# Order of the ScalarE work at the end of the first layer's run-sum, update and normalise pipeline

A Trainium2 kernel in raw Bass, reviewed for correctness before it was run.

## The reference

~~~python
import numpy as np
import jax
import jax.numpy as jnp
def _softmax(x, axis=-1):
    return jax.nn.softmax(x, axis=axis)
def _gelu(x):
    return jax.nn.gelu(x, approximate=True)
def _silu(x):
    return jax.nn.silu(x)
def _sigmoid(x):
    return jax.nn.sigmoid(x)
def _layernorm(x, axis=-1, eps=1e-05):
    m = jnp.mean(x, axis=axis, keepdims=True)
    v = jnp.var(x, axis=axis, keepdims=True)
    return (x - m) / jnp.sqrt(v + eps)
def _scatter_add(tgt, idx, src, axis=0):
    return tgt.at[idx].add(src)
def _segment_sum(src, seg, n):
    return jax.ops.segment_sum(src, seg, n)
kernel_name = 'mk_gnn_resnorm_d2_gnn_r64_d3580a'
def setup_inputs(seed: int=0):
    np.random.seed(seed)
    _w = jnp.asarray
    def _rec_inputs():
        import jax
        import jax.numpy as jnp
        _gk = jax.random.key(seed)
        x = -0.000202 + 1 * jax.random.normal(jax.random.fold_in(_gk, 1), (50000, 128), jnp.float32)
        src = jax.random.randint(jax.random.fold_in(_gk, 2), (25000,), 0, 50000, jnp.int32)
        dst = jax.random.randint(jax.random.fold_in(_gk, 3), (25000,), 0, 50000, jnp.int32)
        _o = jnp.argsort(dst, stable=True)
        src = src[_o]
        dst = dst[_o]
        edge_attr3_4x1 = jax.random.uniform(jax.random.fold_in(_gk, 12), (25000, 4, 1), jnp.float32, 0.0, 1)
        edge_attr_70 = 0.000111316 + 1.00009 * jax.random.normal(jax.random.fold_in(_gk, 13), (25000, 70), jnp.float32)
        return (x, src, dst, edge_attr3_4x1, edge_attr_70)
    x, src, dst, edge_attr3_4x1, edge_attr_70 = _rec_inputs()
    def _L0_gnn_setup():
        import jax, jax.numpy as jnp
        import numpy as np
        N_NODES = 50000
        IN_C = 128
        OUT_C = 128
        EDGE_F = 65
        N_EDGES = 12500
        EDGE_ATTR_COLS = 70
        key = jax.random.key(seed)
        ks = jax.random.split(key, 10)
        fcat = 3 * IN_C + EDGE_F
        sc = lambda d: 1.0 / np.sqrt(d)
        return {'x': jax.random.normal(ks[0], (N_NODES, IN_C), dtype=jnp.float32), 'edge_index': jax.random.randint(ks[1], (2, N_EDGES), 0, N_NODES, dtype=jnp.int32), 'edge_attr': jax.random.normal(ks[2], (N_EDGES, EDGE_ATTR_COLS), dtype=jnp.float32), 'Wf': jax.random.normal(ks[3], (fcat, IN_C), dtype=jnp.float32) * sc(fcat), 'bf': jnp.zeros((IN_C,), dtype=jnp.float32), 'Wq': jax.random.normal(ks[4], (IN_C, IN_C), dtype=jnp.float32) * sc(IN_C), 'Wk': jax.random.normal(ks[5], (IN_C, IN_C), dtype=jnp.float32) * sc(IN_C), 'Wa': jax.random.normal(ks[6], (IN_C, 1), dtype=jnp.float32) * sc(IN_C), 'Wu': jax.random.normal(ks[7], (IN_C, OUT_C), dtype=jnp.float32) * sc(IN_C), 'bu': jnp.zeros((OUT_C,), dtype=jnp.float32)}
    _L0_gnn_all = _L0_gnn_setup()
    _L0_gnn_in = {k: v for k, v in _L0_gnn_all.items() if k in ('Wf', 'bf', 'Wq', 'Wk', 'Wa', 'Wu', 'bu')}
    del _L0_gnn_all
    def _L1_gnn_setup():
        import jax, jax.numpy as jnp
        import numpy as np
        N_NODES = 50000
        N_EDGES = 12500
        N_HEADS = 4
        FEAT = 128
        key = jax.random.key(seed)
        k1, k2, k3, k4 = jax.random.split(key, 4)
        h = jax.random.normal(k1, (N_NODES, FEAT), dtype=jnp.float32)
        e = jax.random.uniform(k2, (N_EDGES, N_HEADS, 1), dtype=jnp.float32)
        src = jax.random.randint(k3, (N_EDGES,), 0, N_NODES, dtype=jnp.int64)
        dst = jax.random.randint(k4, (N_EDGES,), 0, N_NODES, dtype=jnp.int64)
        return {'h': h, 'e': e, 'src': src, 'dst': dst}
    _L1_gnn_all = _L1_gnn_setup()
    _L1_gnn_in = {k: v for k, v in _L1_gnn_all.items() if k in ()}
    del _L1_gnn_all
    return {'x': x, 'src': src, 'dst': dst, 'edge_attr3_4x1': edge_attr3_4x1, 'edge_attr_70': edge_attr_70, 'L0_gnn_Wf': _L0_gnn_in['Wf'], 'L0_gnn_bf': _L0_gnn_in['bf'], 'L0_gnn_Wq': _L0_gnn_in['Wq'], 'L0_gnn_Wk': _L0_gnn_in['Wk'], 'L0_gnn_Wa': _L0_gnn_in['Wa'], 'L0_gnn_Wu': _L0_gnn_in['Wu'], 'L0_gnn_bu': _L0_gnn_in['bu']}
def reference(x, src, dst, edge_attr3_4x1, edge_attr_70, L0_gnn_Wf, L0_gnn_bf, L0_gnn_Wq, L0_gnn_Wk, L0_gnn_Wa, L0_gnn_Wu, L0_gnn_bu):
    import jax
    import jax.numpy as jnp
    def _L0_gnn_ref(x, edge_index, edge_attr, Wf, bf, Wq, Wk, Wa, Wu, bu):
        import jax, jax.numpy as jnp
        import numpy as np
        N_NODES = 50000
        IN_C = 128
        OUT_C = 128
        EDGE_F = 65
        N_EDGES = 12500
        EDGE_ATTR_COLS = 70
        src = edge_index[0]
        tgt = edge_index[1]
        ni = x[src]
        nj = x[tgt]
        mask = (edge_attr[:, 0:1] < 8).astype(x.dtype)
        fcat = jnp.concatenate([ni, nj, ni - nj, edge_attr[:, :EDGE_F]], axis=1)
        f = jax.nn.elu(fcat @ Wf + bf) * mask
        scale = IN_C ** (-0.5)
        q = ni @ Wq
        k = f @ Wk
        a = jnp.tanh(q * k * scale @ Wa)
        numerator = jnp.exp(a)
        a_sum = jax.ops.segment_sum(a, src, num_segments=N_NODES)
        denominator = jnp.exp(a_sum)[src]
        s = numerator / denominator
        z = s * f
        aggr = jax.ops.segment_sum(z, src, num_segments=N_NODES)
        return (x + aggr) @ Wu + bu
    def _L1_gnn_ref(h, e, src, dst):
        import jax, jax.numpy as jnp
        import numpy as np
        N_NODES = 50000
        N_EDGES = 12500
        N_HEADS = 4
        FEAT = 128
        N = h.shape[0]
        H = e.shape[-2]
        x = h.reshape(N, H, -1)
        src2 = jnp.concatenate([src, dst])
        dst2 = jnp.concatenate([dst, src])
        e2 = jnp.concatenate([e, e], axis=0)
        e_sum = jax.ops.segment_sum(e2, dst2, num_segments=N)
        e2 = e2 / e_sum[dst2]
        gamma = 0.0
        loop = jnp.arange(N, dtype=src.dtype)
        src3 = jnp.concatenate([src2, loop])
        dst3 = jnp.concatenate([dst2, loop])
        e3 = jnp.concatenate([e2, jnp.full((N, H, 1), gamma, dtype=e.dtype)], axis=0)
        e3 = jnp.where((src3 == dst3)[:, None, None], gamma, e3)
        def f(y):
            return jax.ops.segment_sum(y[src3] * e3, dst3, num_segments=N)
        dt = jnp.asarray(1.0, dtype=h.dtype)
        k1 = f(x)
        k2 = f(x + dt * k1 / 3)
        k3 = f(x + dt * (k2 - k1 / 3))
        k4 = f(x + dt * (k1 - k2 + k3))
        y = x + dt * 0.125 * (k1 + 3 * (k2 + k3) + k4)
        return y.reshape(N, -1)
    edge_index = jnp.stack([src, dst])
    x = _layernorm(x + _L0_gnn_ref(x, edge_index, edge_attr_70, L0_gnn_Wf, L0_gnn_bf, L0_gnn_Wq, L0_gnn_Wk, L0_gnn_Wa, L0_gnn_Wu, L0_gnn_bu), axis=-1)
    x = _layernorm(x + _L1_gnn_ref(x, edge_attr3_4x1, src, dst), axis=-1)
    return x
_drawn_inputs = setup_inputs
def setup_inputs(seed=0):
    import zlib
    import numpy as np
    out = dict(_drawn_inputs(seed))
    spreads = {'L0_gnn_bf': (0.0, 0.1), 'L0_gnn_bu': (0.0, 0.1)}
    factors = {'L0_gnn_Wq': 3.77, 'L0_gnn_Wk': 3.805, 'L0_gnn_Wa': 3.708}
    for name, (base, spread) in spreads.items():
        noise = np.random.default_rng([zlib.crc32(name.encode()), seed]).standard_normal(out[name].shape)
        drawn = base * np.exp(spread * noise) if base else spread * noise
        out[name] = jnp.asarray(drawn.astype(out[name].dtype))
    for name, factor in factors.items():
        out[name] = (out[name] * factor).astype(out[name].dtype)
    return out
~~~

## The kernel before

This version deadlocked:

~~~text
DeadlockException: Deadlock detected!
simulate(): machine quiescent with 46 timeline(s) still parked — deadlock:
  core 0 I-15723: parked on SemWait { wait: SyncWait { sync_type: semaphore, id: 179, ant_name: Some("s_mv"), wait_mode: sem_ge_imm, wait_value: Some(48), wait_reg: None }, receive_overhead_ns: 8 }
  core 0 I-15725: parked on DeviceAcquire { device: Engine { engine: Activation, component: WAIT_STAGE }, role: OTHER, parts: DeviceParts { mask: 65535, mode: 0 } }
  core 0 I-15728: parked on DeviceAcquire { device: Engine { engine: Activation, component: WAIT_STAGE }, role: OTHER, parts: DeviceParts { mask: 65535, mode: 0 } }
  core 0 I-20876: parked on SemWait { wait: SyncWait { sync_type: semaphore, id: 171, ant_name: Some("s_dec"), wait_mode: sem_ge_imm, wait_value: Some(50), wait_reg: None }, receive_overhead_ns: 7 }
  core 0 I-20877: parked on DeviceAcquire { device: Engine { engine: DVE, component: WAIT_STAGE }, role: OTHER, parts: DeviceParts { mask: 65535, mode: 0 } }
  core 0 I-20878: parked on DeviceAcquire { device: Engine { engine: DVE, component: WAIT_STAGE }, role: OTHER, parts: DeviceParts { mask: 65535, mode: 0 } }
  core 0 I-20879: parked on DeviceAcquire { device: Engine { engine: DVE, component: WAIT_STAGE }, role: OTHER, parts: DeviceParts { mask: 65535, mode: 0 } }
  core 0 I-20881: parked on DeviceAcquire { device: Engine { engine: DVE, component: WAIT_STAGE }, role: OTHER, parts: DeviceParts { mask: 65535, mode: 0 } }
[cut]
~~~

Parts that the change does not touch are left out, as marked.

~~~python
from contextlib import ExitStack
import struct
import concourse.bass as bass
from concourse import mybir
F32 = mybir.dt.float32
I32 = mybir.dt.int32
ALU = mybir.AluOpType
ACT = mybir.ActivationFunctionType
N = 50000
E = 25000
D = 128
H = 4
HF = D // H
EF = 65
AF = 70
EPS = 1e-5
Q = 4
ST = Q * 128
NS = -(-E // ST)
LASTP = (E - (NS - 1) * ST) // Q
LP0 = LASTP // 16 * 16
assert LASTP * Q == E - (NS - 1) * ST
W = 264
FZ, FA, FE, FX = 1, 129, 130, 134
FAR = W - 1
NPT = 6
C = 392
M = 128 * C
B = 8
NB = C // B
SN = 512
EP, EC = 125, 200
MID = (N - 1) / 2
BIAS = 255.5
PAD_ID = 2 * E
PAD = struct.unpack("f", struct.pack("I", int(N - MID + BIAS) << 16 | PAD_ID))[0]
FAR_OFF = float(1 << 20)
FLIPS = {k: 2 if k == 9 else 1 for k in range(1, 17)}
EARLY = [(k, j) for k in range(1, 10) for j in range(k - 1, -1, -1)]
PER_STEP = 9
TURN0 = len(EARLY) // PER_STEP
TURNS = 14
SORT_STEPS = TURN0 + TURNS
AHEAD = 3
DECODE = SORT_STEPS - AHEAD
SORT2 = DECODE + 3
SPREAD = SORT2 + SORT_STEPS
LATE = SPREAD + 2
FAR_STEPS = 8
DR = 3
DC = N // 128 // DR
DMAIN = DC * DR * 128
DREST = N - DMAIN
DSLOTS = 44
def sort_before(k):
    return 1 + sum(FLIPS[i] + 2 * i + (2 if i >= 10 else 0) for i in range(1, k))
SORTED = sort_before(17)
# ... lines 58 to 65 left out
def build(nc, x, src, dst, e_in, Wf, bf, Wa, Wu, bu, x_t, ea_t, ea_0, wqk_in, out):
    rows_e = nc.dram_tensor("rows_e", (2 * E + 8, W), F32).ap()
    pairs = rows_e[0:2 * E, :].rearrange("(e r) w -> e (r w)", r=2)
    sorted_d = nc.dram_tensor("sorted_d", (128 * SN,), F32).ap()
    far_d = nc.dram_tensor("far_d", (128 * SN,), F32).ap()
    x1s = nc.dram_tensor("x1s", (M, D), F32).ap()
    da_d = nc.dram_tensor("da_d", (M, D + 1), F32).ap()
    res_d = nc.dram_tensor("res_d", (M, D), F32).ap()
    u = [nc.dram_tensor(f"u{i}", (M, D), F32).ap() for i in range(3)]
    total = [nc.dram_tensor(f"total{i}", (M, D), F32).ap() for i in range(2)]
    with ExitStack() as ctx:
        def sb(name, shape, dt=F32, stage=None):
            return (stage or ctx).enter_context(nc.sbuf_tensor(name, shape, dt))
        def sem(name):
            return ctx.enter_context(nc.semaphore(name))
        psum = ctx.enter_context(nc.psum_tensor("psum", [128, 4096], F32))
# ... lines 82 to 168 left out
        attr_in = [sem(f"inputs_in{i}") for i in range(4)]
        put_out = [sem(f"tile_out{i}") for i in range(NPT)]
        (turned, turned_sb, mm_done, mask_set, neg_set, ex_set, act_set, logit_set, masked_set, att_set,
         exp_set, msg_w_set, z_set) = (
# ... lines 173 to 184 left out
        with nc.Block(no_gpsimd_drain=True) as block:
            @block.sync
            def _(sp):
# ... lines 188 to 219 left out
                for s in range(NS):
# ... lines 221 to 224 left out
                    if s == NS - 1:
                        sp.dma_start(to[0:LP0], held_rows[0:LP0]).then_inc(put_out[i], 16)
                        sp.dma_start(to[LP0:LASTP], held_rows[LP0:LASTP]).then_inc(put_out[i], 16)
                    else:
                        sp.dma_start(to, held_rows).then_inc(put_out[i], 16)
                    if s + 4 < NS:
                        attr_load(s + 4)
# ... lines 232 to 249 left out
                    if 0 <= k < LATE // FAR_STEPS:
                        for n in range(NPT):
                            last = (k + 1) * FAR_STEPS - 1
                            sp.wait_ge(put_out[(last - n) % NPT], ((last - n) // NPT + 1) * 16)
                        e0, hw = k * FAR_STEPS * ST, SN // 2
                        two = far_pair[:, :].rearrange("p (c w) -> p c w", w=2)
                        sp.dma_start(pairs[e0:e0 + FAR_STEPS * ST, FAR:FAR + 2].rearrange("(p c) w -> p c w", c=hw),
                                     two[e0 // hw:e0 // hw + FAR_STEPS * ST // hw]).then_inc(far_out, 16)
                for i in range(NPT):
                    sp.wait_ge(put_out[i], put_count(i))
                sp.wait_ge(far_out, 16 + LATE // FAR_STEPS * 16)
                sp.wait_ge(pad_out, 16)
                sp.wait_ge(u_in, 16 * (1 + B))
            @block.gpsimd
            def _(g):
# ... lines 265 to 267 left out
                for s in range(NS):
# ... lines 269 to 280 left out
                    else:
                        g.wait_ge(put_out[i], (s // NPT) * 16)
                    for r in range(2):
                        for j in range(Q):
# ... lines 285 to 291 left out
            def _(pe):
# ... lines 293 to 312 left out
                for s in range(NS):
# ... lines 314 to 327 left out
                    t.then_inc(mm_done, 1)
                    for n, first in ((0, -AHEAD), (1, SORT2)):
                        if first + TURN0 <= s < first + SORT_STEPS:
                            turn(n, s - first - TURN0)
                    if s == DECODE + 1:
                        pe.wait_ge(dec_set, 7)
# ... lines 334 to 338 left out
            def _(act):
# ... lines 340 to 352 left out
                def messages(s):
# ... lines 354 to 359 left out
                    for j in range(Q):
                        act.activation(pt[i][:, j, 0, FZ:FZ + D], act_f[par][:, j * 128:(j + 1) * 128], ACT.Identity,
                                       bias=w_neg[par][:, j:j + 1], scale=w_msg[par][:, j:j + 1])
                    if s >= LATE:
                        if s == LATE:
# ... lines 365 to 377 left out
                def attention(s):
# ... lines 379 to 381 left out
                    if s >= 1:
                        act.wait_ge(msg_w_set, s)
                    act.activation(exp_att[:, :], pt[s % NPT][:, :, 0, FA], ACT.Exp).then_inc(exp_set, 1)
                for s in range(NS):
                    par = s % 2
# ... lines 387 to 391 left out
                    if s >= 1:
                        act.wait_ge(ex_set, s)
                    act.activation(neg[:, :].rearrange("p (j f) -> p j f", j=Q), b_h[par], ACT.Relu, scale=-1.0).then_inc(neg_set, 1)
                    act.wait_ge(neg_set, s + 1)
                    if s >= 1:
                        act.wait_ge(act_set, s)
                    act.activation(ex[:, :], neg[:, :], ACT.Exp, scale=-1.0).then_inc(ex_set, 1)
                    for n, first in ((0, -AHEAD), (1, SORT2)):
                        if first + TURN0 <= s < first + SORT_STEPS:
                            copy_sorted(n, s - first - TURN0)
                attention(NS - 1)
                messages(NS - 1)
            @block.vector
            def _(v):
# ... lines 406 to 600 left out
                for s in range(NS):
# ... lines 602 to 616 left out
                        v.scalar_tensor_tensor(junk[:, j, :], act_f[par][:, c], -1.0, b_t[par][:, j, :], ALU.add, ALU.mult,
                                               accum_out=logit[:, j:j + 1]).then_inc(logit_set, 1)
                    v.wait_ge(logit_set, (s + 1) * Q)
                    if s == 0:
                        v.wait_ge(mask_set, 1)
                    if s >= 1:
                        v.wait_ge(att_set, s)
                    v.tensor_tensor(masked[:, :], logit[:, :], mask[:, s, :], ALU.mult).then_inc(masked_set, 1)
                    sorts = [(n, first) for n, first in ((0, -AHEAD), (1, SORT2)) if max(first, 0) <= s < first + SORT_STEPS]
                    for n, first in sorts:
                        sort_some(n, s - first, s)
                    if s == DECODE + 1:
                        chains()
                    if s == DECODE + 2:
                        end_rows()
                    if s == SPREAD:
                        far_ends()
                    if not sorts:
                        message_weights(s)
                    if s == DECODE:
                        decode()
        held.close()
        z_psum = [psum[:, i * 1024:(i + 1) * 1024] for i in range(2)]
        turned_psum = psum[:, 2048:3072]
        new_psum = psum[:, 3072:4096]
        carried_psum = psum[:, 512:512 + D + 1]
        wt = psum[:, 1024:1024 + (C - B) * H].rearrange("p (c h) -> p c h", h=H)
        wt_rest = sb("wt_rest", [128, B, H])
        inv = sb("inv", [128, C, H])
        cont_in = sb("cont_in", [128, C])
        inv_first = sb("inv_first", [128, H])
        cross_sum = sb("cross_sum", [128, D])
        far_row = sb("far_row", [128, C], I32)
        out_idx = sb("out_idx", [128, C], I32)
        fix_idx = sb("fix_idx", [128, 1], I32)
        goes_on = [sb(f"goes_on{i}", [128, B * D]) for i in range(2)]
        last_z = sb("last_z", [128, D + 1])
        cross = sb("cross", [128, D])
        rows_g = sb("rows_g", [128, D + 1])
        x_a = sb("x_a", [128, D])
        res1 = sb("res1", [128, D])
        new1 = sb("new1", [128, D])
        stats = sb("stats", [128, B, 6])
        stats1 = sb("fix_stats", [128, 6])
        mv1 = sb("fix_mv", [128, 2])
        log_v1, rstd1, shift1 = (sb(n, [128, 1]) for n in ("fix_log_v", "fix_rstd", "fix_shift"))
        mv = [sb(f"mv{i}", [128, B, 2]) for i in range(3)]
        log_v = [sb(f"log_v{i}", [128, B]) for i in range(2)]
        rstd = [sb(f"rstd{i}", [128, B]) for i in range(3)]
        shift = [sb(f"shift{i}", [128, B]) for i in range(3)]
        res = [sb(f"new_res{i}", [128, B, D]) for i in range(3)]
        normed = [sb(f"normed{i}", [128, B, D]) for i in range(3)]
        edge_s = sb("edge_s", [128, C, H])
        e_sum = sb("e_sum", [128, H, C])
        stage = ctx.enter_context(ExitStack())
        NG = 5
        gs = [sb(f"gs{i}", [128, B, W], F32, stage) for i in range(NG)]
        da = [sb(f"da{i}", [128, B, D + 1], F32, stage) for i in range(3)]
        xa_t = [sb(f"rows_t{i}", [128, B * 128], F32, stage) for i in range(2)]
        a_run = sb("a_run", [128, C], F32, stage)
        far_f = sb("far_f", [128, C], F32, stage)
        differ = sb("differ", [128, C], F32, stage)
        skip = sb("skip", [128, C], F32, stage)
        skip1 = sb("skip1", [128, 1], F32, stage)
        e_last = sb("e_last", [128, H], F32, stage)
        e_carry = sb("e_carry", [128, H], F32, stage)
        decay1 = sb("decay1", [128, 1], F32, stage)
        x_a0 = sb("x_a0", [128, D], F32, stage)
        xa_t1 = sb("xa_t1", [128, 128], F32, stage)
        tail_junk = sb("tail_junk", [128, H, C], F32, stage)
        NP = NB + 1
        def wide(b):
            return B if b < NB - 1 else B // 2
        def first(b):
            return min(b * B, C - B) if b < NB else C - B // 2
        def halves(b):
            return sum(wide(k) // 4 for k in range(b + 1))
        def rows_landed(b):
            return (len(range(b % NG, NS, NPT)) * Q * 2 + times(b, NG) * B - (B - wide(b))) * 16
        def da_stored(b):
            return put_count(b % 3) + times(b, 3) * 16
        x1_out = [sem(f"s_x1_out{i}") for i in range(3)]
        (s_on, s_copied, s_first, s_run, s_last, s_a, s_dec, s_far, s_da, s_turned, s_turned_sb, s_mm, s_res,
         s_stat, s_mv, s_log, s_rstd, s_shift, s_normed) = (
             sem("s_" + n) for n in ("on", "copied", "first", "run", "last", "a", "dec", "far", "da", "turned",
                                     "turned_sb", "mm", "res", "stat", "mv", "log", "rstd", "shift", "normed"))
        f_carried, f_rows, f_dec, f_sum, f_turned, f_turned_sb, f_mm, f_norm, f_new, f_out, f_log = (
            sem("f_" + n) for n in ("carried", "rows", "dec", "sum", "turned", "turned_sb", "mm", "norm", "new", "out",
                                    "log"))
        cont_set, wt_set, last_done, far_row_set, idx_set, wu_i_set = (
            sem("n_" + n) for n in ("cont_set", "wt_set", "last_done", "far_row_set", "idx_set", "wu_i_set"))
        def times(b, n):
            return b // n + 1
        def sorted_rows(t, b, w=D):
            return t[0:M, :].rearrange("(p c) f -> p c f", c=C)[:, first(b):first(b) + wide(b), 0:w]
        def z_view(b):
            return z_psum[b % 2][:, 0:D * wide(b)].rearrange("p (f j) -> p f j", j=wide(b))
        def own_sync(sp):
            for b in range(NP + 2):
                if b < NP:
                    sp.wait_ge(s_da, b + 1)
                    sp.dma_start(sorted_rows(da_d, b, D + 1), da[b % 3][:, 0:wide(b), :]).then_inc(put_out[b % 3], 16)
                if b >= 2:
                    k = b - 2
                    sp.wait_ge(s_normed, k + 1)
                    sp.dma_start(sorted_rows(x1s, k), normed[k % 3][:, 0:wide(k), :]).then_inc(x1_out[k % 3], 16)
        def own_gpsimd(g):
            for b in range(NP):
                if b >= NG:
                    g.wait_ge(s_res, b - NG + 1)
                for j in range(wide(b)):
                    c = first(b) + j
                    g.indirect_dma_start(gs[b % NG][:, j, :], None, rows_e[:, :], bass.IndirectOffsetOnAxis(
                        ap=edge_id[:, c:c + 1], axis=0)).then_inc(x_in[b % NG], 16)
            for i in range(3):
                g.wait_ge(put_out[(NP - 1 - i) % 3], da_stored(NP - 1 - i))
            g.indirect_dma_start(rows_g[:, :], None, da_d[:, :], bass.IndirectOffsetOnAxis(
                ap=first_idx[:, 0:1], axis=0)).then_inc(f_rows, 16)
            for i in range(3):
                g.wait_ge(x1_out[(NP - 1 - i) % 3], times(NP - 1 - i, 3) * 16)
            g.wait_ge(f_new, 1)
            g.indirect_dma_start(x1s[:, :], bass.IndirectOffsetOnAxis(ap=first_idx[:, 0:1], axis=0),
                                 new1[:, :], None).then_inc(f_out, 16)
            g.wait_ge(f_out, 16)
        def own_tensor(pe):
            def update(b):
                if b >= 1:
                    pe.wait_ge(s_res, b)
                for i in range(wide(b) // 4):
                    pe.matmul(new_psum[:, i * 512:(i + 1) * 512], first_row[:, :],
                              bu8[:, 0:4, :].rearrange("p j f -> p (j f)"), start=True, stop=False)
                pe.wait_ge(s_turned_sb, halves(b))
                for j in range(wide(b)):
                    t = pe.matmul(new_psum[:, j * D:(j + 1) * D], xa_t[b % 2][:, j * 128:(j + 1) * 128], wu[:, :],
                                  start=False, stop=(j % 4 == 3))
                t.then_inc(s_mm, 1)
            for b in range(NP):
                if b == NP - 2:
                    pe.wait_ge(s_last, NP + 1)
                    pe.matmul(carried_psum, chain[:, :], last_z[:, :], start=True, stop=True).then_inc(f_carried, 1)
                if b >= 1:
                    update(b - 1)
                pe.wait_ge(s_da, b + 1)
                for j in range(wide(b)):
                    t = pe.transpose(turned_psum[:, j * 128:(j + 1) * 128], da[b % 3][:, j, 0:D], ident[:, :])
                    if j % 4 == 3:
                        t.then_inc(s_turned, 1)
            update(NP - 1)
            pe.wait_ge(f_sum, 3)
            pe.transpose(turned_psum[:, 0:128], x_a[:, :], ident[:, :]).then_inc(f_turned, 1)
            pe.matmul(turned_psum[:, 512:512 + D], first_row[:, :], bu8[:, 0, :], start=True, stop=False)
            pe.wait_ge(f_turned_sb, 1)
            pe.matmul(turned_psum[:, 512:512 + D], xa_t1[:, :], wu[:, :], start=False, stop=True).then_inc(f_mm, 1)
            pe.wait_ge(wt_set, 9)
            pe.matmul(z_psum[1][:, 512:512 + H], chain[:, :], e_last[:, :], start=True, stop=True
                      ).then_inc(last_done, 1)
        def own_scalar(act):
            act.preload_act_table_set("natural_log_exp_and_others")
            def pattern(b):
                if b == 0:
                    act.wait_ge(cont_set, 2)
                if b >= 2:
                    act.wait_ge(s_run, b - 1)
                act.copy(goes_on[b % 2][:, 0:D * wide(b)].rearrange("p (f j) -> p f j", j=wide(b)),
                         cont_in[:, first(b):first(b) + wide(b)].unsqueeze(1).to_broadcast([128, D, wide(b)])).then_inc(s_on, 1)
            def copy_rows(b):
                act.wait_ge(x_in[b % NG], rows_landed(b))
                if b >= 2:
                    act.wait_ge(s_da, b - 1)
                act.copy(z_view(b).rearrange("p f j -> p j f"), gs[b % NG][:, 0:wide(b), FZ:FZ + D]).then_inc(s_copied, 1)
            def root(b):
                act.wait_ge(s_mv, b + 1)
                act.activation(log_v[b % 2][:, 0:wide(b)], mv[b % 3][:, 0:wide(b), 1], ACT.Ln, bias=eps_t[:, 0:1]).then_inc(s_log, 1)
                act.wait_ge(s_log, b + 1)
                act.activation(rstd[b % 3][:, 0:wide(b)], log_v[b % 2][:, 0:wide(b)], ACT.Exp, scale=-0.5).then_inc(s_rstd, 1)
            pattern(0)
            copy_rows(0)
            for b in range(NP + 2):
                if b == NP - 2:
                    copy_rows(b + 1)
                    pattern(b + 1)
                if 2 <= b <= NP:
                    root(b - 2)
                if b < NP:
                    act.wait_ge(s_a, b + 1)
                    if b >= 3:
                        act.wait_ge(put_out[b % 3], da_stored(b - 3))
                        act.wait_ge(s_turned, halves(b - 3))
                    act.activation(da[b % 3][:, 0:wide(b), D], a_run[:, first(b):first(b) + wide(b)], ACT.Exp, scale=-1.0
                                   ).then_inc(s_dec, 1)
                if 1 <= b <= NP:
                    for i in range(wide(b - 1) // 4):
                        act.wait_ge(s_turned, halves(b - 2) + i + 1)
                        if b >= 3:
                            act.wait_ge(s_mm, b - 2)
                        act.copy(xa_t[(b - 1) % 2][:, i * 512:(i + 1) * 512], turned_psum[:, i * 512:(i + 1) * 512]
                                 ).then_inc(s_turned_sb, 1)
                if b == NP:
                    act.wait_ge(f_carried, 1)
                    act.activation(decay1[:, :], carried_psum[:, D:D + 1], ACT.Exp, scale=-1.0).then_inc(f_dec, 1)
                if b == NP + 1:
                    act.wait_ge(f_turned, 1)
                    act.copy(xa_t1[:, :], turned_psum[:, 0:128]).then_inc(f_turned_sb, 1)
                if b + 1 < NP and b != NP - 2:
                    copy_rows(b + 1)
                    pattern(b + 1)
                if b < NP:
                    act.copy(edge_s[:, first(b):first(b) + wide(b), :], gs[b % NG][:, 0:wide(b), FE:FE + H])
                if b == NP + 1:
                    root(b - 2)
                    act.wait_ge(f_norm, 3)
                    act.activation(log_v1[:, :], mv1[:, 1:2], ACT.Ln, bias=eps_t[:, 0:1]).then_inc(f_log, 1)
                    act.wait_ge(f_log, 1)
                    act.activation(rstd1[:, :], log_v1[:, :], ACT.Exp, scale=-0.5).then_inc(f_log, 1)
                if 2 <= b:
                    k = b - 2
                    act.wait_ge(s_shift, k + 1)
                    if k >= 3:
                        act.wait_ge(x1_out[k % 3], times(k - 3, 3) * 16)
                    for j in range(wide(k)):
                        t = act.activation(normed[k % 3][:, j, :], res[k % 3][:, j, :], ACT.Identity,
                                           bias=shift[k % 3][:, j:j + 1], scale=rstd[k % 3][:, j:j + 1])
                    t.then_inc(s_normed, 1)
            act.wait_ge(f_norm, 4)
            act.activation(new1[:, :], res1[:, :], ACT.Identity, bias=shift1[:, 0:1], scale=rstd1[:, 0:1]
                           ).then_inc(f_new, 1)
        def own_vector(v):
            v.tensor_tensor(wu_i[:, :], wu[:, :], ident[:, :], ALU.add).then_inc(wu_i_set, 1)
            v.tensor_copy(cont_in[:, :], cont[:, :]).then_inc(cont_set, 1)
            v.wait_ge(cont_set, 1)
            v.memset(cont_in[:, :].rearrange("p (b j) -> p b j", j=B)[:, :, 0], 0.0)
            v.memset(cont_in[:, C - B // 2:C - B // 2 + 1], 0.0).then_inc(cont_set, 1)
            def new_rows(b):
                v.wait_ge(s_mm, b + 1)
                if b >= 3:
                    v.wait_ge(s_normed, b - 2)
                v.tensor_tensor(res[b % 3][:, 0:wide(b), :], gs[b % NG][:, 0:wide(b), FX:FX + D],
                                new_psum[:, 0:wide(b) * D].rearrange("p (j f) -> p j f", f=D), ALU.add).then_inc(s_res, 1)
                v.wait_ge(s_res, b + 1)
                for j in range(wide(b)):
                    t = v.bn_stats(stats[:, j, :], res[b % 3][:, j, :])
                t.then_inc(s_stat, 1)
                v.wait_ge(s_stat, b + 1)
                for j in range(wide(b)):
                    t = v.bn_aggr(mv[b % 3][:, j, :], stats[:, j, :])
                t.then_inc(s_mv, 1)
            def sums(b):
                cols = slice(first(b), first(b) + wide(b))
                z, zf = z_psum[b % 2], z_view(b)
                v.wait_ge(x_in[b % NG], rows_landed(b))
                if b >= 1:
                    v.wait_ge(s_a, b)
                v.tensor_tensor_scan(a_run[:, cols], cont[:, cols], gs[b % NG][:, 0:wide(b), FA],
                                     a_run[:, first(b) - 1:first(b)] if b else 0.0, ALU.mult, ALU.add).then_inc(s_a, 1)
                v.tensor_tensor(far_f[:, cols], gs[b % NG][:, 0:wide(b), 0], gs[b % NG][:, 0:wide(b), FAR], ALU.add
                                ).then_inc(s_far, 1)
                v.wait_ge(s_copied, b + 1)
                if b >= 1:
                    v.wait_ge(s_last, b)
                    v.scalar_tensor_tensor(zf[:, :, 0], last_z[:, 0:D], cont[:, first(b):first(b) + 1], zf[:, :, 0],
                                           ALU.mult, ALU.add).then_inc(s_first, 1)
                    v.wait_ge(s_first, b)
                v.wait_ge(s_on, b + 1)
                v.tensor_tensor_scan(z[:, 0:D * wide(b)], goes_on[b % 2][:, 0:D * wide(b)], z[:, 0:D * wide(b)], 0.0,
                                     ALU.mult, ALU.add).then_inc(s_run, 1)
                v.wait_ge(s_run, b + 1)
                v.tensor_copy(last_z[:, 0:D], zf[:, :, wide(b) - 1]).then_inc(s_last, 1)
                if b == NP - 1:
                    v.wait_ge(s_a, NP)
                    v.tensor_copy(last_z[:, D:D + 1], a_run[:, C - 1:C]).then_inc(s_last, 1)
            def decayed_rows(b):
                v.wait_ge(s_dec, b + 1)
                for j in range(wide(b)):
                    t = v.scalar_tensor_tensor(da[b % 3][:, j, 0:D], z_view(b)[:, :, j], da[b % 3][:, j, D:D + 1],
                                               gs[b % NG][:, j, FX:FX + D], ALU.mult, ALU.add)
                t.then_inc(s_da, 1)
            def shifts(k):
                v.wait_ge(s_rstd, k + 1)
                v.scalar_tensor_tensor(shift[k % 3][:, 0:wide(k)], mv[k % 3][:, 0:wide(k), 0], -1.0, rstd[k % 3][:, 0:wide(k)],
                                       ALU.mult, ALU.mult).then_inc(s_shift, 1)
            for b in range(NP - 2):
                sums(b)
                decayed_rows(b)
                if b >= 2:
                    shifts(b - 2)
                if b == NP - 3:
                    sums(NP - 2)
                    sums(NP - 1)
                if b >= 1:
                    new_rows(b - 1)
            decayed_rows(NP - 2)
            shifts(NP - 4)
            decayed_rows(NP - 1)
            new_rows(NP - 3)
            shifts(NP - 3)
            new_rows(NP - 2)
            shifts(NP - 2)
            v.wait_ge(f_rows, 16)
            v.wait_ge(f_dec, 1)
            v.scalar_tensor_tensor(x_a0[:, :], carried_psum[:, 0:D], rows_g[:, D:D + 1], rows_g[:, 0:D],
                                   ALU.mult, ALU.add).then_inc(f_sum, 1)
            v.wait_ge(f_sum, 1)
            v.tensor_tensor(x_a0[:, :], x_a0[:, :], x_first[:, :], ALU.subtract).then_inc(f_sum, 1)
            v.wait_ge(f_sum, 2)
            v.scalar_tensor_tensor(x_a[:, :], x_a0[:, :], decay1[:, 0:1], x_first[:, :], ALU.mult, ALU.add
                                   ).then_inc(f_sum, 1)
            new_rows(NP - 1)
            v.wait_ge(f_mm, 1)
            v.tensor_tensor(res1[:, :], x_first[:, :], turned_psum[:, 512:512 + D], ALU.add).then_inc(f_norm, 1)
            v.wait_ge(f_norm, 1)
            v.bn_stats(stats1[:, :], res1[:, :]).then_inc(f_norm, 1)
            v.wait_ge(f_norm, 2)
            v.bn_aggr(mv1[:, :], stats1[:, :]).then_inc(f_norm, 1)
            shifts(NP - 1)
            v.wait_ge(f_log, 2)
            v.scalar_tensor_tensor(shift1[:, :], mv1[:, 0:1], -1.0, rstd1[:, :], ALU.mult, ALU.mult).then_inc(f_norm, 1)
            v.wait_ge(s_far, NP)
            v.tensor_copy(far_row[:, :], far_f[:, :]).then_inc(far_row_set, 1)
            v.wait_ge(s_turned_sb, NB * 2)
            for h in range(H):
                v.tensor_tensor_scan(e_sum[:, h, :], cont[:, :], edge_s[:, :, h], 0.0, ALU.mult, ALU.add
                                     ).then_inc(wt_set, 1)
            v.tensor_tensor(differ[:, :], far_f[:, :], end_f[:, 0:C], ALU.not_equal).then_inc(wt_set, 1)
            v.wait_ge(wt_set, 5)
            for h in range(H):
                v.tensor_copy(e_last[:, h:h + 1], e_sum[:, h, C - 1:C]).then_inc(wt_set, 1)
            v.wait_ge(last_done, 1)
            v.tensor_copy(e_carry[:, :], z_psum[1][:, 512:512 + H]).then_inc(wt_set, 1)
            v.wait_ge(wt_set, 10)
            v.tensor_tensor(wt, edge_s[:, 0:C - B, :], differ[:, 0:C - B].unsqueeze(2).to_broadcast([128, C - B, H]),
                            ALU.mult)
            v.tensor_tensor(wt_rest[:, :, :], edge_s[:, C - B:C, :],
                            differ[:, C - B:C].unsqueeze(2).to_broadcast([128, B, H]), ALU.mult).then_inc(wt_set, 1)
            v.wait_ge(wt_set, 11)
            for h in range(H):
                v.scalar_tensor_tensor(e_sum[:, h, :], in_first[:, :], e_carry[:, h:h + 1], e_sum[:, h, :],
                                       ALU.mult, ALU.add).then_inc(wt_set, 1)
            v.wait_ge(wt_set, 15)
            v.scalar_tensor_tensor(e_sum[:, :, :], e_sum[:, :, :], 0.0, e_sum[:, :, :],
                                   ALU.is_equal, ALU.add).then_inc(wt_set, 1)
            v.wait_ge(wt_set, 16)
            v.reciprocal(e_sum[:, :, :], e_sum[:, :, :]).then_inc(wt_set, 1)
            v.wait_ge(wt_set, 17)
            v.tensor_copy(inv[:, :, :], e_sum[:, :, :].rearrange("p h c -> p c h"))
            v.memset(cont_in[:, C - B // 2:C - B // 2 + 1], 0.0).then_inc(cont_set, 1)
            for h in range(H):
                v.tensor_tensor_reduce(tail_junk[:, h, :], e_sum[:, h, :], is_end[:, :], 1.0, 0.0, ALU.mult, ALU.add,
                                       inv_first[:, h:h + 1]).then_inc(wt_set, 1)
            v.memset(cross_sum[:, :], 0.0)
            v.tensor_tensor(skip[:, :], not_last[:, :], is_end[:, :], ALU.max).then_inc(idx_set, 1)
            v.wait_ge(idx_set, 1)
            v.scalar_tensor_tensor(out_idx[:, :], skip[:, :], FAR_OFF, keyf[:, :], ALU.mult, ALU.add).then_inc(idx_set, 1)
            v.tensor_scalar(skip1[:, :], ends_here[:, :], -FAR_OFF, FAR_OFF, ALU.mult, ALU.add).then_inc(idx_set, 1)
            v.wait_ge(idx_set, 3)
            v.tensor_tensor(fix_idx[:, :], skip1[:, :], keyf[:, 0:1], ALU.add).then_inc(idx_set, 1)
            v.wait_ge(wt_set, 21)
            v.wait_ge(idx_set, 4)
        flat = [t[:, :, :].rearrange("p j f -> p (j f)") for t in gs]
        gx = [flat[i][:, 0:B * D] for i in range(4)]
        tail_of = [flat[i][:, B * W - B * D:B * W].rearrange("p (j f) -> p j f", j=B) for i in range(NG)]
        xp = tail_of[0:3]
        tp = [*tail_of[3:5], flat[4][:, 0:B * D].rearrange("p (j f) -> p j f", j=B)]
        us = [t[:, :, :].rearrange("p j f -> p (j f)")[:, 0:B * D].rearrange("p (j f) -> p j f", j=B) for t in da]
        tn = [sb(f"tn{i}", [128, B, D]) for i in range(3)]
        z_all = z_psum[0]
# ... lines 982 to 1004 left out
        def d_load(sp, k):
            if 0 <= k <= DC:
                P, RR = d_shape(k)
# ... lines 1008 to 1011 left out
        def d_store(sp, k):
            if 0 <= k <= DC:
                P, RR = d_shape(k)
                sp.wait_ge(d_normed_set, k + 1)
                sp.dma_start(d_rows(out, k), d_normed[k % 4][0:P, 0:RR, :]).then_inc(d_out[k % 4], 16)
        def d_tensor(pe, k):
            if k > DC:
                return
            P, RR = d_shape(k)
# ... lines 1021 to 1030 left out
        def d_scalar(act, k):
            if 3 <= k <= DC + 3:
                n = k - 3
                P, RR = d_shape(n)
                act.wait_ge(d_mv_set, n + 1)
                act.activation(d_log_v[n % 2][0:P, 0:RR], d_mv[n % 3][0:P, 0:RR, 1], ACT.Ln,
                               bias=eps2_t[0:P, 0:1], scale=1.0 + EPS / 4).then_inc(d_log, 1)
                act.wait_ge(d_log, n + 1)
                act.activation(d_rstd[n % 3][0:P, 0:RR], d_log_v[n % 2][0:P, 0:RR], ACT.Exp, scale=-0.5
                               ).then_inc(d_rstd_set, 1)
            if 4 <= k <= DC + 4:
                n = k - 4
                P, RR = d_shape(n)
# ... lines 1044 to 1046 left out
                for r in range(RR):
                    t = act.activation(d_normed[n % 4][0:P, r, :], d_res[n % 3][0:P, r, :], ACT.Identity,
                                       bias=d_shift[n % 3][0:P, r:r + 1], scale=d_rstd[n % 3][0:P, r:r + 1])
                t.then_inc(d_normed_set, 1)
        def d_add(v, k):
            if 2 <= k <= DC + 2:
                n = k - 2
                P, RR = d_shape(n)
# ... lines 1055 to 1060 left out
        def d_statistics(v, k):
            if 2 <= k <= DC + 2:
                n = k - 2
                P, RR = d_shape(n)
# ... lines 1065 to 1068 left out
        def d_shifts(v, k):
            if 3 <= k <= DC + 3:
                n = k - 3
                P, RR = d_shape(n)
# ... lines 1073 to 1075 left out
        def d_moments(v, k):
            if 2 <= k <= DC + 2:
                n = k - 2
                P, RR = d_shape(n)
# ... lines 1080 to 1089 left out
        def o_root(act, k):
            act.wait_ge(o_mv, k + 1)
            act.activation(log_v[k % 2][:, :], mv[k % 3][:, :, 1], ACT.Ln, bias=eps_t[:, 0:1]).then_inc(o_log, 1)
            act.wait_ge(o_log, k + 1)
            act.activation(rstd[k % 3][:, :], log_v[k % 2][:, :], ACT.Exp, scale=-0.5).then_inc(o_rstd, 1)
        def o_scale(act, k):
            act.wait_ge(o_shift, k + 1)
            if k >= 3:
                act.wait_ge(put_rows[k % 3], times(k - 3, 3) * B * 16)
            for j in range(B):
                t = act.activation(normed[k % 3][:, j, :], res[k % 3][:, j, :], ACT.Identity,
                                   bias=shift[k % 3][:, j:j + 1], scale=rstd[k % 3][:, j:j + 1])
            t.then_inc(o_normed, 1)
        def o_shifts(v, k):
# ... lines 1104 to 1131 left out
        PIECES = [(b, 0, B) for b in range(NB - 1)] + [(NB - 1, 0, B // 2), (NB - 1, B // 2, B)]
        NPC = len(PIECES)
        RUNS = 2 * NPC - 1
# ... lines 1135 to 1143 left out
        def hop(h):
# ... lines 1145 to 1263 left out
            def hop_scalar(act):
# ... lines 1265 to 1295 left out
                if h == 3:
# ... lines 1297 to 1301 left out
                    act.wait_ge(f_log, 3)
                    act.activation(rstd1[:, :], log_v1[:, :], ACT.Exp, scale=-0.5).then_inc(f_log, 1)
                    act.wait_ge(f_norm, 8)
                    act.activation(new1[:, :], res1[:, :], ACT.Identity, bias=shift1[:, 0:1], scale=rstd1[:, 0:1]
                                   ).then_inc(f_new, 1)
            def hop_vector(v):
# ... lines 1308 to 1488 left out
_INS = ['x', 'src', 'dst', 'edge_attr3_4x1', 'L0_gnn_Wf', 'L0_gnn_bf', 'L0_gnn_Wa', 'L0_gnn_Wu', 'L0_gnn_bu']
def kernel(**inputs):
# ... lines 1491 to 1496 left out
    for name in _INS:
        a = _np.ascontiguousarray(inputs[name])
        arrays[f"in_{name}_dram"] = a
        args.append(nc.dram_tensor(f"in_{name}_dram", a.shape, _mybir.dt.from_np(a.dtype), kind="ExternalInput").ap())
# ... lines 1501 to 1505 left out
    args.append(nc.dram_tensor("x_t_dram", x_t.shape, _mybir.dt.from_np(x_t.dtype), kind="ExternalInput").ap())
# ... lines 1507 to 1512 left out
    for name, a in more.items():
        arrays[name] = _np.ascontiguousarray(a)
        args.append(nc.dram_tensor(name, a.shape, _mybir.dt.from_np(a.dtype), kind="ExternalInput").ap())
    args.append(nc.dram_tensor("out_0_dram", (N, D), _mybir.dt.float32, kind="ExternalOutput").ap())
# ... lines 1517 to 1520 left out
~~~

## The change

The first layer is a software pipeline over NP = 50 column blocks, and its last two blocks are half as wide. VectorE now runs both last running sums early, so that the value carried across partitions is ready sooner. The change puts the `Exp(-a)` step of ScalarE into a helper, `decay(b)`. It issues the last block's decay together with the one before it, in trip NP - 2, so that VectorE can form both blocks' decayed rows before it turns to the remaining new rows.

~~~diff
--- before.py
+++ after.py
@@ -788,23 +788,27 @@
                 act.wait_ge(s_mv, b + 1)
                 act.activation(log_v[b % 2][:, 0:wide(b)], mv[b % 3][:, 0:wide(b), 1], ACT.Ln, bias=eps_t[:, 0:1]).then_inc(s_log, 1)
                 act.wait_ge(s_log, b + 1)
                 act.activation(rstd[b % 3][:, 0:wide(b)], log_v[b % 2][:, 0:wide(b)], ACT.Exp, scale=-0.5).then_inc(s_rstd, 1)
+            def decay(b):
+                act.wait_ge(s_a, b + 1)
+                if b >= 3:
+                    act.wait_ge(put_out[b % 3], da_stored(b - 3))
+                    act.wait_ge(s_turned, halves(b - 3))
+                act.activation(da[b % 3][:, 0:wide(b), D], a_run[:, first(b):first(b) + wide(b)], ACT.Exp, scale=-1.0
+                               ).then_inc(s_dec, 1)
             pattern(0)
             copy_rows(0)
             for b in range(NP + 2):
                 if b == NP - 2:
                     copy_rows(b + 1)
                     pattern(b + 1)
                 if 2 <= b <= NP:
                     root(b - 2)
-                if b < NP:
-                    act.wait_ge(s_a, b + 1)
-                    if b >= 3:
-                        act.wait_ge(put_out[b % 3], da_stored(b - 3))
-                        act.wait_ge(s_turned, halves(b - 3))
-                    act.activation(da[b % 3][:, 0:wide(b), D], a_run[:, first(b):first(b) + wide(b)], ACT.Exp, scale=-1.0
-                                   ).then_inc(s_dec, 1)
+                if b < NP - 1:
+                    decay(b)
+                if b == NP - 2:
+                    decay(b + 1)
                 if 1 <= b <= NP:
                     for i in range(wide(b - 1) // 4):
                         act.wait_ge(s_turned, halves(b - 2) + i + 1)
                         if b >= 3:
~~~

## The check

The check is the build for the chip, then a run in the instruction-level simulator with its race detector on. The run must end, and the outputs must be finite and agree with the reference within bounds. The ways it can end:

A. it passes
B. a data race: two accesses to the same memory (SBUF, PSUM or DRAM) that nothing orders, a PSUM bank conflict among them
C. a semaphore race: a wait that different increments can meet, or an increment or clear that is not ordered with a wait and can change what the wait sees
D. deadlock or hang: instructions wait on each other for ever, whether the build finds the cycle, the simulator stops, or the run times out
E. NaN or inf turns up in an output or on the way
F. wrong values: finite, but they differ from the reference by more than the check allows
G. a read of memory that was never written or still holds another tile's data, or an access out of bounds
H. the build refuses the kernel: no space, an operand or instruction that the hardware rules do not allow, or a check of the builder such as low-precision accumulation
I. the chip stops the program with an error

## The review, before the run

**Sizes.** C = 392, B = 8, NB = 49 and NP = 50. `wide` is 8 up to block 47 and 4 for blocks 48 and 49. `halves(47)`, `halves(48)` and `halves(49)` are 96, 97 and 98.

**The old cycle.** ScalarE stood in `root(47)`, waiting for `s_mv >= 48`. VectorE stood in `decayed_rows(49)`, waiting for `s_dec >= 50`. VectorE reaches `new_rows(47)` only after `decayed_rows(49)`, and `decay(49)` came after `root(47)`. Now `decay(49)` is issued in trip 48, before `root(47)`.

**ScalarE trip 48, wait by wait.**
- `copy_rows(49)` needs `s_da >= 48`. `decayed_rows(47)` supplies it, fed by `decay(47)` in trip 47.
- `pattern(49)` needs `s_run >= 48`, from `sums(47)`.
- `root(46)` needs `s_mv >= 47`. `new_rows(46)` runs after `sums(48)` and `sums(49)`, whose copies and patterns are already issued. `update(46)` needs `s_turned_sb >= 94`, from trip 47.
- `decay(48)` needs `s_a >= 49`, the store of block 45 and `halves(45)`.
- `decay(49)` needs `s_a >= 50`, `put_out[1] >= da_stored(46)` and `s_turned >= 94`. The sync queue needs at most `s_normed >= 44` before it stores block 46. PE's transposes of block 46 need `s_da >= 47`. None of these depends on later ScalarE work.
- The copies of turned block 47 need `s_turned` 95 and 96, and `s_mm >= 46`.
- The normalise step for k = 46 needs `shifts(46)`, which follows `decayed_rows(48)`.

**Trips 49 to 51.**
- `root(47)` needs `new_rows(47)`, hence `update(47)`. PE does this after the carried matmul, whose `s_last >= NP + 1` is met by 50 block copies plus one extra. `s_turned_sb` is 96 by then.
- `root(48)` needs `update(48)`, with `s_turned_sb >= 97` from trip 49.
- `decay1` is issued in trip 50 before the wait for `s_shift >= 49`, and `shifts(48)` precedes VectorE's `f_dec` wait.
- `f_turned` in trip 51 comes after `f_sum >= 3`. `root(49)` follows `new_rows(49)`, which precedes VectorE's `f_mm` wait. No cycle remains.

**Counts.** `decay` runs for 0 to 48 and once for 49, so `s_dec` ends at 50, in order and from one engine. The wait `v.wait_ge(s_turned_sb, NB * 2)` asks for 98, exactly `halves(49)`.

**`da` reuse.** `da[1]` last held block 46. Its DMA reader is closed by `da_stored(46)` and its PE reader by `halves(46)`. VectorE's writes of block 49 follow `s_dec >= 50`, so they inherit both. Blocks 47 and 48 lie in `da[2]` and `da[0]`.

**`a_run`.** `decay(49)` reads columns 388 to 391 after `s_a >= 50`. No later scan writes them.

**PSUM.** Narrow block 48 uses bank 0 and block 49 bank 2. `carried_psum` is bank 1, whose last user was block 46, finished before `s_last` reaches 51. ScalarE's read of bank 1 and VectorE's are ordered by `f_dec`. Transposes use banks 4 and 5 and updates use 6 and 7, guarded by `s_turned_sb` and `s_res`. The later matmul into `z_psum[1][:, 512:516]` is bank 3, ordered by `wt_set` and `last_done`.

**Other rotating buffers.** `new_rows(b)` waits for `s_normed >= b - 2`, which protects `res` and then `shift` in the tail. `mv` and `rstd` are protected by the `s_rstd` waits in `shifts`. Refilling `gs[4]` waits for `s_res >= 45`. That also implies ScalarE's `edge_s` copy of block 44, since the turned copies come after it.

**Numerics.** Every block gets the same operation on the same operands. `cont_in` is zeroed at 384 and 388, and the carry enters through `cont[:, first(b)]`.

**Least trust.** The untouched tail after the old stop deserves it: the last rows, the cross-partition fix-up and the hops. The previous run stopped before these, and much of the hop code is not shown. `edge_s` has no semaphore of its own and relies on ScalarE finishing in order before the last `s_turned_sb`, which holds here.

A 0.81, B 0.06, C 0.02, D 0.05, E 0.01, F 0.03, G 0.01, H 0.005, I 0.005

Forecast: A

## The result

The version passed the check. It also gave the right result on a Trainium2 chip.

## Why

**The earlier run decides the main point.** In that version ScalarE's program has, in trip 49, `root(b - 2)`, that is `root(47)`, and after it the `Exp` of block 49, which raises `s_dec` to 50. VectorE's program has `decayed_rows(NP - 1)`, block 49, and after it `new_rows(NP - 3)`, block 47, which raises `s_mv` to 48.

ScalarE waited in `root(47)` for `s_mv` 48, held behind VectorE's `decayed_rows(49)`. VectorE waited there for `s_dec` 50, held behind `root(47)`. The trace shows both waits, `s_mv` at 48 and `s_dec` at 50. With only the decay moved, the run ends and the result is right.

**Why trip 48 can hold `decay(49)`.** Its first wait, `act.wait_ge(s_a, b + 1)`, asks for 50. VectorE issues `sums(NP - 2)` and `sums(NP - 1)` after `decayed_rows(47)`, which needs `decay(47)`, and `shifts(45)`, which needs `root(45)`, both from trip 47. The scan that gives the fiftieth `s_a` then needs the copy and pattern of block 48, both issued in trip 47.

Issued ahead of `decay(47)`, the pair would have closed a new cycle, since `sums(48)` stands behind `decayed_rows(47)` (not run).

**The `da[1]` slot.** Blocks 46 and 49 share it, and the decay now comes earlier, so its guards carry the change.
- `act.wait_ge(put_out[b % 3], da_stored(b - 3))` covers the store of block 46. The sync program reaches that store after asking for at most `s_normed` 44, which ScalarE gives in trip 45.
- `act.wait_ge(s_turned, halves(b - 3))` asks for 94, the transposes of block 46.

Both use the helper's own `b`. With `halves(b - 1)` the wait would be 97, for transposes of block 48. PE reaches those after `update(47)`, which needs `s_turned_sb` 96, and ScalarE gives 96 only later in trip 48. That would be a deadlock (not run).

**The count.** `if b < NP - 1` gives decays 0 to 48 and `if b == NP - 2` adds 49, so `s_dec` ends at 50, in block order. Had `b < NP` stayed, trip 49 would have written column `D` of `da[1]` again with nothing ordering it after the DMA that stores block 49, which reads that column (not run).

**The rest of the tail.** After the decays, trip 48 copies turned block 47, which lets PE pass `update(47)` and VectorE pass `new_rows(47)`. `root(47)` in trip 49 then has its producer ahead of it.

`decay1` stands in trip 50 before the wait for `s_shift` 49. VectorE issues `shifts(48)` before `v.wait_ge(f_dec, 1)`, so neither blocks the other.

**PSUM.** Narrow block 48 fills only bank 0 and block 49 only bank 2. `carried_psum` is bank 1. Its last block, 46, was read by `decayed_rows(46)`, and PE has waited for `s_da` 48 before the carried matmul.

**What is not settled.** No run with a single guard removed is shown, so the guards rest on the code. The earlier run stopped in this phase, so it says nothing of the hops. For those there is only the final pass.

## On a chip

The Trainium skill's "ScalarE: Activation LUTs" page gives `exp` a measured error of up to 165 ULP on trn2 for inputs in [1, 2). With that error in the `Exp` steps, the result of the chip run was still right for these inputs.

## The review in hindsight

The review forecast a pass, and it passed. The deciding step was "None of these depends on later ScalarE work", reached by giving each wait of `decay(49)` its number and finding the producer: `s_a` 50, the store of block 46 and `s_turned` 94. It then followed trips 49 to 51 far enough to rule out a second cycle behind the first.

One reason is misattributed: "`mv` and `rstd` are protected by the `s_rstd` waits in `shifts`". That holds for `mv`. For `rstd`, the `s_rstd` wait orders only VectorE's read after ScalarE's write. One thing that keeps `root(k)` from overwriting `rstd[k % 3]` while VectorE still reads block k - 3 is ScalarE's own `act.wait_ge(s_shift, k + 1)`, passed for block k - 3 in trip k - 1, before `root(k)` in trip k + 2. The conclusion stands.

## What to carry to other kernels

When one engine's work in a software pipeline is moved earlier, write the programs of its partner engines side by side for the last trips, with wait values, and check that no wait stands ahead of the work that its own producer needs. Then check that the moved step takes its slot-reuse guards with it, indexed by its own block and not by the trip. Last, count the increments over all trips, so that the moved step runs exactly once and in order.
